# A change to a kernel

A Trainium2 kernel in raw Bass. Each change is traced through the code before it is run; then its result is given, and at the end why.

## The inputs

From the reference program:

~~~python
kernel_name = 'mk_decoder_postln_d2_seqx_r8_5b4922'
~~~

The reference program's inputs, by name, type and shape:

~~~text
x: float32 [8, 128, 256]
ctx_2048: float32 [8, 128, 256]
mask_BxSxS2_ff0: float32 [8, 128, 128]
L0_attn_Wq: float32 [256, 256]
L0_attn_bq: float32 [256]
L0_attn_Wk: float32 [256, 256]
L0_attn_bk: float32 [256]
L0_attn_Wv: float32 [256, 256]
L0_attn_bv: float32 [256]
L0_attn_Wo: float32 [256, 256]
L0_attn_bo: float32 [256]
L0_attn_alibi_slopes: float32 [16]
L0_xattn_ssm_kernel: float32 [16, 256]
L0_xattn_D: float32 [16]
L0_ffn_router_w: float32 [256, 8]
L0_ffn_router_b: float32 [8]
L0_ffn_expert_w: float32 [8, 256, 256]
L0_ffn_expert_b: float32 [8, 256]
L0_ffn_out_w: float32 [256, 256]
L0_ffn_out_b: float32 [256]
L1_attn_Wq: float32 [256, 256]
L1_attn_Wk: float32 [256, 256]
L1_attn_Wv: float32 [256, 256]
L1_attn_Wo: float32 [256, 256]
L1_attn_gamma: float32 [16]
L1_attn_beta: float32 [16]
L1_xattn_wq: float32 [256, 256]
L1_xattn_bq: float32 [256]
L1_xattn_wk: float32 [256, 256]
L1_xattn_bk: float32 [256]
L1_xattn_wv: float32 [256, 256]
L1_xattn_bv: float32 [256]
L1_xattn_wo: float32 [256, 256]
L1_xattn_bo: float32 [256]
L1_ffn_w_gate: float32 [1024, 256]
L1_ffn_w_up: float32 [1024, 256]
L1_ffn_w_down: float32 [256, 1024]
~~~

## The kernel

This version passes the check below. Parts that the changes do not touch are left out, as marked.

~~~python
from contextlib import ExitStack
import concourse.bass as bass
from concourse import mybir
F32 = mybir.dt.float32
BF16 = mybir.dt.bfloat16
ALU = mybir.AluOpType
ACT = mybir.ActivationFunctionType
AX = mybir.AxisListType
B, S, D = 8, 128, 256
H, HD = 16, 16
PAD = 32
LANES, GROUPS = 4, 4
KC = D // 128
MH, MD = 16, 8
E = 8
FF = 1024
FC = FF // 128
LN_EPS = 1e-5
Q_EPS = 1e-8
ACT_EPS = 1e-5
ROUND = 1.5 * 2.0 ** 23
A, MIX, MOE, LIN, CROSS, FFN = range(6)
ATT = {A: 0, LIN: 1, CROSS: 2}
STG = {A: 0, MOE: 1, LIN: 2}
SEMAPHORES = """
# ... lines 26 to 38 left out
LOADS = "x x_rest const a a_small ctx toep moe moe_small moe_bias lin cross mask ffn0 ffn1 ffn2".split()
def loop(eng, visit, first):
    with eng.Fori(first // 2, B // 2) as t:
        visit(2 * t, 0)
        visit(2 * t + 1, 1)
OPEN, REST = "open", "rest"
HEADS, RESIDUAL = "heads", "residual"
def join(tail, last, head, first, after=None, order=None):
# ... lines 47 to 60 left out
def at(s, skew):
    e = s - skew
    return e if not isinstance(s, int) or 0 <= e < B else None
def half_of(n, j):
    return 2 * n - 1 + j
def past(e, first):
    return not isinstance(e, int) or e >= first
def build(nc, t_in, out):
    st = ExitStack()
    with st:
        def sb(name, shape, dt=F32):
            return st.enter_context(nc.sbuf_tensor(name, shape, dt))
        def psum(name, shape, dt=F32):
            return st.enter_context(nc.psum_tensor(name, shape, dt))
# ... lines 75 to 116 left out
        c_swb = sb("c_swb", [128, 2, D])
# ... lines 118 to 159 left out
        sx = sb("sx", [128, 2])
# ... lines 161 to 185 left out
        expert_h = big[:, :, 0:2048].rearrange("p r (q n) -> p r q n", q=E // 2)
        q_sc = big[:, 1, 2048:2560].rearrange("p (r n) -> p r n", r=2)
        o8 = big[:, 1, 2560:3072].rearrange("p (r n) -> p r n", r=2)
        c_diag = shared[:, 0:512].rearrange("p (j n) -> p j n", j=2 * KC)
# ... lines 190 to 203 left out
        g0 = psum("g0", [128, 512])
        g1 = psum("g1", [128, 512])
        g2 = psum("g2", [128, 512])
        g3 = psum("g3", [128, 512])
        m = {n: st.enter_context(nc.semaphore(n)) for n in SEMAPHORES}
        load = {n: st.enter_context(nc.semaphore("load_" + n)) for n in LOADS}
        block = st.enter_context(nc.Block())
        def entry(t, b):
            return t[:, b, :] if isinstance(b, int) else t[:, bass.ds(b, 1), :]
        def heads(ap):
            return ap.rearrange("p (h d) -> p h d", d=HD)
        def half(ap):
            return ap.bitcast(BF16)
        @block.sync
        def _(sp):
            def get(dst, name, group):
                sp.dma_start(dst, t_in[name]).then_inc(load[group], 16)
# ... lines 221 to 246 left out
            get(beta[:, :], "beta", "lin")
            get(c_raw[:, :, :, :], "c_raw", "cross")
            get(c_wk[:, :, :], "c_wk", "cross")
            get(c_wv[:, :, :], "c_wv", "cross")
            get(c_bias[:, :, :], "c_bias", "cross")
            get(mask_sb[:, :, :], "mask", "mask")
            get(had[:, :, :], "had", "mask")
# ... lines 254 to 263 left out
        def _(pe):
            def turn(dst, src, idm, n=KC):
                for c in range(n):
                    last = pe.transpose(dst[:, c * 128:(c + 1) * 128], src[:, c * 128:(c + 1) * 128], idm[:, :])
                return last
            def product(dst, lhs_t, w):
                n = w.shape[1]
                for c in range(n):
                    last = pe.matmul(dst, lhs_t[:, c * 128:(c + 1) * 128], w[:, c, :], start=(c == 0), stop=(c == n - 1))
                return last
            def attention(layer, base, stage_base):
                cross = layer == CROSS
                idm = ident_h if cross else ident
                def weighted_sum(v, vp, halves=(0, 1)):
                    w = probs_t if cross else probs[:, vp, :]
                    pe.wait_ge(m["v"], base + (min(v + 2, B) if isinstance(v, int) else v + 2))
                    for j in halves:
                        if cross:
                            pe.wait_ge(m["pt"], half_of(v + 1, j))
                        else:
                            pe.wait_ge(m["probs"], half_of(base + v + 1, j))
                        for g in range(GROUPS):
                            for i in (2 * j, 2 * j + 1):
                                last = pe.matmul(g2[32 * i:32 * i + 32, g * S:(g + 1) * S], v_aug[:, vp, LANES * g + i, :],
                                                 w[:, i * 512 + g * S:i * 512 + (g + 1) * S], start=True, stop=True)
                    if j == 1:
                        last.then_inc(m["pv"], 1)
                def project(f, p):
                    if cross:
                        pe.wait_ge(m["xt"], base + f + 1)
                        product(g1[:, 0:D], xi_t[:, p, :], c_wint[:, 0, :, :]).then_inc(m["qk_ps"], 1)
                    else:
                        pe.wait_ge(m["xt"], base + f + 1)
                        product(g1[:, :], x_t[:, p, :], (a_wqk if layer == A else l_wqk)[:, :, :]).then_inc(m["qk_ps"], 1)
                def project_keys(f, p):
                    pe.wait_ge(m["ctx_staged"], f + 1)
                    product(g1[:, D:2 * D], ctx_s[:, p, :, :].rearrange("p c s -> p (c s)"), c_wk[:, :, :])
                def project_values(f, p):
                    if cross:
                        if isinstance(f, int) and f == 0:
                            pe.wait_ge(m["pv_sb"], base)
                        ctx = ctx_s[:, p, :, :].rearrange("p c s -> p (c s)")
                        product(g2[:, 0:D], ctx, c_wv[:, :, :]).then_inc(m["v_ps"], 1)
                    else:
                        product(g2[:, 0:D], x_t[:, p, :], (a_wv if layer == A else l_wv)[:, :, :]).then_inc(m["v_ps"], 1)
                def turn_sums(z, p):
                    if layer > A or past(z, 1):
                        pe.wait_ge(m["ln_sum"], layer * B + z)
                    pe.wait_ge(m["pv_sb"], base + z + 1)
                    turn(g3, o_sum[:, p, :], ident, GROUPS).then_inc(m["sum_ps"], 1)
                def turn_heads(z, p):
                    if cross:
                        pe.wait_ge(m["o_int"], z + 1)
                        turn(half(g3[:, 0:128]), oi[:, p, :], idm).then_inc(m["ot_ps"], 1)
                    else:
                        pe.wait_ge(m["o_n"], base + z + 1)
                        turn(g3, o_n[:, p, :], idm).then_inc(m["ot_ps"], 1)
                def output(z, p):
                    pe.wait_ge(m["ot"], base + z + 1)
                    if cross:
                        product(g3[:, D:2 * D], oi_t[:, p, :], c_wint[:, 1, :, :]).then_inc(m["out_ps"], 1)
                    else:
                        product(g3[:, D:2 * D], o_t[:, p, :], (a_wo if layer == A else l_wo)[:, :, :]).then_inc(m["out_ps"], 1)
                def turn_qk(f, p):
                    n = base + f + 1
                    pe.wait_ge(m["q_pad"], n)
                    turn(g0, q_pad[:, p, :, :].rearrange("p h d -> p (h d)"), ident, GROUPS).then_inc(m["qt_ps"], 1)
                    pe.wait_ge(m["k_pad"], n)
                    turn(g1, k_pad[:, p, :, :].rearrange("p h d -> p (h d)"), ident, GROUPS).then_inc(m["kt_ps"], 1)
                def score(f, v, p):
                    n = base + f + 1
                    pe.wait_ge(m["qt"], n)
                    pe.wait_ge(m["kt"], n)
                    rows = HD + 2 if layer == A else HD
                    for j in range(2):
                        if cross and v is not None:
                            pe.wait_ge(m["pt"], half_of(v + 1, j))
                        elif cross:
                            pe.wait_ge(m["scores_read"], 4 * B)
                        elif past(f, 1):
                            pe.wait_ge(m["scores_read"], half_of(n - 1, j))
                        elif layer == LIN:
                            pe.wait_ge(m["gelu"], E // 2 * B)
                        for g in range(GROUPS):
                            for i in (2 * j, 2 * j + 1):
                                lane = slice(32 * i, 32 * i + rows)
                                k, q = k_t[lane, p, g * S:(g + 1) * S], q_t[lane, p, g * S:(g + 1) * S]
                                a, b = (q, k) if cross else (k, q)
                                last = pe.matmul(sc[:, i, g * S:(g + 1) * S], a, b, start=True, stop=True)
                        last.then_inc(m["scores"], 1)
                def turn_weights(v, vp):
                    for j in range(2):
                        pe.wait_ge(m["cross_exped"], half_of(v + 1, j))
                        for i in (2 * j, 2 * j + 1):
                            last = turn(sc[:, i, :], probs[:, vp, i * 512:(i + 1) * 512], ident, GROUPS)
                        last.then_inc(m["pt_ps"], 1)
                def visit(s, p, part=None):
                    f, v, z = at(s, 0), at(s, 1), at(s, 2)
                    if f is not None and part != REST:
                        if cross:
                            pe.wait_ge(m["x_int"], f + 1)
                            turn(half(g0[:, 0:128]), xi[:, p, :], idm).then_inc(m["xt_ps"], 1)
                            project_keys(f, p)
                        else:
                            pe.wait_ge(m["x_staged"], stage_base + f + 1)
                            turn(g0, xs[:, p, :], idm).then_inc(m["xt_ps"], 1)
                    if z is not None and part != REST:
                        turn_sums(z, p)
                    if f is not None and part != REST:
                        project(f, p)
                        if layer == LIN:
                            project_values(f, p)
                    if part == OPEN:
                        return
                    if layer == A and z is not None:
                        turn_heads(z, p)
                    if f is not None and layer != LIN:
                        project_values(f, p)
                    if layer == LIN and z is not None:
                        turn_heads(z, p)
                    if layer == LIN and v is not None:
                        weighted_sum(v, 1 - p, (0,))
                    if z is not None and not cross:
                        output(z, p)
                    if cross and f is None and z is not None:
                        turn_heads(z, p)
                        output(z, p)
                    if f is not None:
                        turn_qk(f, p)
                    if layer == LIN and v is not None:
                        weighted_sum(v, 1 - p, (1,))
                    if layer == A and v is not None:
                        weighted_sum(v, 1 - p)
                    if cross and v is not None:
                        turn_weights(v, 1 - p)
                    if cross and f is not None and z is not None:
                        turn_heads(z, p)
                        output(z, p)
                    if f is not None:
                        score(f, v, p)
                    if cross and v is not None:
                        weighted_sum(v, 1 - p)
                return visit
            pe.wait_ge(load["const"], 48)
            pe.wait_ge(load["a"], 48)
            visit_a = attention(A, 0, 0)
            join(None, 0, visit_a, 2)
            loop(pe, visit_a, 2)
            def cross_weights():
                pe.wait_ge(m["w_int"], 1)
                for w in range(2):
                    for ic in range(KC):
                        for oc in range(KC):
                            at_col = (w * KC + ic) * D + oc * 128
                            last = pe.transpose(half(g0[:, :])[:, at_col:at_col + 128],
                                                c_int[:, w, oc, ic * 128:(ic + 1) * 128], ident_h[:, :])
                last.then_inc(m["w_int_ps"], 1)
                for j in range(2 * KC):
                    last = pe.matmul(g1[:, j * 128:(j + 1) * 128], ones[:, :], c_diag[:, j, :], start=True, stop=True)
                last.then_inc(m["w_scale_ps"], 1)
            visit_a(B, 0)
            visit_a(B + 1, 1)
            def convolve(h):
                pe.wait_ge(m["kv"], KC * (h + 1))
                if h >= 2:
                    pe.wait_ge(m["y_q"], KC * (h - 1))
                r = h % 2
                pe.matmul(sc[:, 2 * r, :], toep[:, h, 0:128], kv[:, r, 0, :], start=True, stop=True).then_inc(m["y_ps"], 1)
                pe.matmul(sc[:, 2 * r + 1, :], toep[:, h, 128:256], kv[:, r, 0, :], start=True, stop=False)
                pe.matmul(sc[:, 2 * r + 1, :], toep[:, h, 0:128], kv[:, r, 1, :], start=False, stop=True).then_inc(m["y_ps"], 1)
            pe.wait_ge(m["toep_ready"], 2)
            pe.wait_ge(m["scores_read"], 2 * B)
            for b in range(B):
                if b == B - 1:
                    convolve(0)
                pe.wait_ge(m["x"], b + 1)
                if b >= 2:
                    pe.wait_ge(m["mix_xt"], b - 1)
                turn((g0, g1)[b % 2], x_res[:, b, :], ident).then_inc(m["mix_xt_ps"], 1)
            convolve(1)
            pe.wait_ge(m["mix_xt"], B)
# ... lines 445 to 454 left out
            def visit_moe(s, p):
# ... lines 456 to 464 left out
                if f is not None:
                    pe.wait_ge(m["moe_xt"], f + 1)
                    product(g1[:, 0:E], x_t[:, p, :], router_w[:, :, :]).then_inc(m["logits"], 1)
                    for q in range(E // 2):
                        if past(f, 1):
# ... lines 470 to 480 left out
            def moe_out(z, p):
                if past(z, 1):
                    pe.wait_ge(m["ln_sum"], MOE * B + z)
                pe.wait_ge(m["moe_ot"], z + 1)
                product(g3[:, 0:D], o_t[:, p, :], out_w[:, :, :]).then_inc(m["moe_out_ps"], 1)
# ... lines 486 to 499 left out
            def rotated(v, p, j):
                if isinstance(v, int) and v == 0 and j == 1:
                    pe.wait_ge(m["ln_sum"], FFN * B)
                if past(v, 1):
                    pe.wait_ge(m["had_sb"], half_of(v, j))
                for q in range(2):
                    dst = (g2, g3)[j][:, q * 256:(q + 1) * 256]
                    lo, hi = (f_ht[:, p, c * 128:(c + 1) * 128] for c in (2 * j + q, 2 * j + q + 4))
                    pe.matmul(dst, lo, had[:, 0:2, :], start=True, stop=False)
                    last = pe.matmul(dst, hi, had[:, 1:3, :], start=False, stop=True)
                last.then_inc(m["had_ps"], 1)
            def visit_ffn(s, p, part=None):
                f, v, z = at(s, 0), at(s, 1), at(s, 2)
                if v is not None:
# ... lines 514 to 516 left out
                    for j in range(2):
                        turn((g0, g1)[j], f_h[:, 1 - p, j * 512:(j + 1) * 512], ident, FC // 2).then_inc(m["ht_ps"], 1)
                    pe.wait_ge(m["ht"], half_of(v + 1, 0))
                if f is not None and part != REST:
                    pe.wait_ge(m["x_int"], B + f + 1)
                    turn(half(g0[:, 0:128]), xi[:, p, :], ident_h).then_inc(m["ffn_xt_ps"], 1)
                if part == OPEN:
                    return
                if v is not None:
# ... lines 526 to 542 left out
                if z is not None:
                    pe.wait_ge(m["z_int"], z + 1)
                    turn(half(g1[:, :]), f_zi[:, p, :], ident_h, FC).then_inc(m["zt_ps"], 1)
                    pe.wait_ge(m["zt"], z + 1)
                    product(g0[:, D:2 * D], f_zt[:, p, :], f_down[:, :, :]).then_inc(m["ffn_out_ps"], 1)
            visit_cross(B, 0)
            visit_ffn(0, 0, OPEN)
            visit_cross(B + 1, 1, OPEN)
            visit_ffn(0, 0, REST)
            visit_cross(B + 1, 1, REST)
            pe.wait_ge(load["mask"], 32)
            visit_ffn(1, 1)
# ... lines 555 to 557 left out
        def _(act):
            def attention(layer, base):
                def banks(j):
                    return sc[:, 2 * j:2 * j + 2, :].rearrange("p i n -> p (i n)")
                def weights(p, j):
                    return probs[:, p, j * 1024:(j + 1) * 1024]
                def summed(v, vp):
                    act.wait_ge(m["pv"], base + v + 1)
                    act.activation(o_sum[:, vp, :], g2[:, :], ACT.Copy).then_inc(m["pv_sb"], 1)
                def turned(n, p):
                    act.wait_ge(m["qt_ps"], n)
                    act.activation(q_t[:, p, :], g0[:, :], ACT.Copy).then_inc(m["qt"], 1)
                    act.wait_ge(m["kt_ps"], n)
                    act.activation(k_t[:, p, :], g1[:, :], ACT.Copy).then_inc(m["kt"], 1)
                def visit(s, p, part=None):
                    f, v = at(s, 0), at(s, 1)
                    n = base + f + 1 if f is not None else None
                    if layer == CROSS:
                        if f is not None and part != REST:
                            act.wait_ge(m["xt_ps"], n)
                            act.activation(xi_t[:, p, :], half(g0[:, 0:128]), ACT.Copy).then_inc(m["xt"], 1)
                        if v is not None and part != REST:
                            for j in range(2):
                                act.wait_ge(m["maxed"], half_of(v + 1, j))
                                for h in range(j * H // 2, (j + 1) * H // 2):
                                    w = probs[:, 1 - p, h * S:(h + 1) * S]
                                    last = act.activation(w, w, ACT.Exp, bias=mx[:, 1 - p, h:h + 1])
                                last.then_inc(m["cross_exped"], 1)
                        if part == OPEN:
                            return
                        if f is not None:
                            turned(n, p)
                        if v is not None:
                            for j in range(2):
                                act.wait_ge(m["pt_ps"], half_of(v + 1, j))
                                act.activation(probs_t[:, j * 1024:(j + 1) * 1024], banks(j), ACT.Copy).then_inc(m["pt"], 1)
                        if v is not None:
                            summed(v, 1 - p)
                        return
                    if layer == LIN and f is not None:
                        act.wait_ge(m["qk_c"], f + 1)
                        act.activation(qk_sq[:, p, :], qk_c[:, p, :], ACT.Square).then_inc(m["qk_sq"], 1)
                        act.wait_ge(m["qk_var"], f + 1)
                        act.activation(qk_sd[:, p, :], qk_var[:, p, :], ACT.Sqrt, scale=1.0 / HD, bias=eps_col[:, :])\
                           .then_inc(m["qk_sd"], 1)
                    if f is not None:
                        turned(n, p)
                    if v is not None:
                        summed(v, 1 - p)
                    if f is not None:
                        for j in range(2):
                            act.wait_ge(m["scores"], half_of(n, j))
                            if layer == A:
                                act.activation(weights(p, j), banks(j), ACT.Tanh, scale=1.0 / (30.0 * HD ** 0.5))\
                                   .then_inc(m["scores_read"], 1)
                                act.wait_ge(m["scores_read"], half_of(n, j))
                                act.activation(weights(p, j), weights(p, j), ACT.Exp, scale=30.0).then_inc(m["exped"], 1)
                            else:
                                act.activation(weights(p, j), banks(j), ACT.Square, scale=HD ** -0.5).then_inc(m["scores_read"], 1)
# ... lines 617 to 627 left out
            act.wait_ge(m["w_scale_ps"], 1)
            act.activation(c_swb[:, :, :].rearrange("p w n -> p (w n)"), g1[:, :], ACT.Copy).then_inc(m["cross_ready"], 1)
            def visit_moe(s, p):
                f = at(s, 0)
                if f is not None:
                    for q in range(E // 2):
                        act.wait_ge(m["h_ps"], 4 * f + q + 1)
                        act.activation(expert_h[:, p, q, :], sc[:, q, :], ACT.Gelu_apprx_tanh).then_inc(m["gelu"], 1)
# ... lines 636 to 643 left out
            def rotated(v, p, j):
                act.wait_ge(m["had_ps"], half_of(v + 1, j))
                act.activation(f_w[:, p, j * 512:(j + 1) * 512], (g2, g3)[j][:, :], ACT.Copy).then_inc(m["had_sb"], 1)
            def visit_ffn(s, p):
                f, v, z = at(s, 0), at(s, 1), at(s, 2)
                if v is not None:
                    for j in range(2):
                        act.wait_ge(m["ht_ps"], half_of(v + 1, j))
                        act.activation(f_ht[:, 1 - p, j * 512:(j + 1) * 512], (g0, g1)[j][:, :], ACT.Copy).then_inc(m["ht"], 1)
                if f is not None:
                    act.wait_ge(m["ffn_xt_ps"], f + 1)
# ... lines 655 to 663 left out
                if z is not None:
                    act.wait_ge(m["zt_ps"], z + 1)
                    act.activation(f_zt[:, p, :], half(g1[:, :]), ACT.Copy).then_inc(m["zt"], 1)
            join(visit_cross, B, visit_ffn, 2)
            loop(act, visit_ffn, 2)
            join(visit_ffn, B + 1, None, 0)
        @block.gpsimd
        def _(pool):
# ... lines 672 to 675 left out
            pool.wait_ge(m["const_ready"], 4)
            def power(dst, base, exponent, done):
                pool.tensor_tensor(dst, base, exponent, ALU.pow).then_inc(done, 1)
            def norms(layer, skew, bias=None):
                def visit(s, p, part=None):
                    if part == REST:
                        return
                    f, z = at(s, 0), at(s, skew)
                    zp = (p + skew) % 2
                    if layer == MOE and f is not None:
                        pool.wait_ge(m["gate_shift"], f + 1)
                        power(ge[:, p, :], euler[:, :], gs[:, p, :], m["gate_exp"])
                    if layer == CROSS and f is not None:
                        if past(f, 2):
                            pool.wait_ge(m["v_ps"], 2 * B + f - 1)
                            pool.sem_inc(m["ctx_free"], 1)
                        src = ctx_t[:, :, f, :] if isinstance(f, int) else ctx_t[:, :, bass.ds(f, 1), :]
                        pool.tensor_copy(ctx_s[:, p, :, :], src).then_inc(m["ctx_staged"], 1)
                    if z is not None:
                        if bias is not None:
                            pool.tensor_tensor(xb[:, zp, :], entry(x_res, z), bias, ALU.add).then_inc(m["xb"], 1)
                        n = layer * B + z + 1
                        pool.wait_ge(m["ln_var"], n)
                        power(rstd[:, zp:zp + 1], veps[:, zp:zp + 1], neghalf[:, 0:1], m["ln_rstd"])
                return visit
            def products(h):
                ch = slice(MD * h, MD * (h + 1))
                if h >= 2:
                    pool.wait_ge(m["y_ps"], 2 * (h - 1))
                for c in range(KC):
                    k = ctx_t[:, c, :, ch]
                    pool.tensor_tensor(kv[:, h % 2, c, :].rearrange("p (b i j) -> p b i j", b=B, i=MD),
                                       k.unsqueeze(3).to_broadcast([128, B, MD, MD]),
                                       k.unsqueeze(2).to_broadcast([128, B, MD, MD]), ALU.mult).then_inc(m["kv"], 1)
# ... lines 710 to 739 left out
            def ternary_total(first, last):
                ks = slice(first, last + 1)
                pool.wait_ge(m["ffn_abs"], last + 1)
                pool.partition_all_reduce(f_total[:, ks], f_abs[:, ks], 128, bass.bass_isa.ReduceOp.add).then_inc(m["ffn_total"], 1)
            join(visit_moe, B + 1, visit_lin, 2)
            ternary_total(0, 1)
            loop(pool, visit_lin, 2)
            pool.wait_ge(load["cross"], 64)
            visit_cross = norms(CROSS, 3, c_bias[:, 3, :])
            def after(k):
                if k == 1:
                    pool.wait_ge(m["x"], CROSS * B)
                    ternary_total(2, 2)
# ... lines 753 to 759 left out
        def _(dve):
            def stage(layer, b, p):
                if layer > A:
                    dve.wait_ge(m["x"], (layer - 1) * B + b + 1)
                elif isinstance(b, int) and b == 1:
                    dve.wait_ge(load["x_rest"], 16)
                dve.tensor_scalar(xs[:, p, :], entry(x_res, b), 1.0, None, ALU.mult).then_inc(m["x_staged"], 1)
            def to_integers(src, big8, dst, scalar, factor, lo, hi, clip, add, done, n):
                dve.tensor_scalar(big8, src, scalar, factor, ALU.mult, ALU.mult).then_inc(clip, 1)
                dve.wait_ge(clip, n)
                dve.tensor_scalar(big8, big8, lo, hi, ALU.max, ALU.min).then_inc(add, 1)
                dve.wait_ge(add, n)
                dve.tensor_scalar(dst, big8, ROUND, -ROUND, ALU.add, ALU.add).then_inc(done, 1)
            def int8_scale(am, s, p, done):
                dve.tensor_scalar(s[:, p:p + 1], am[:, p:p + 1], 1.0 / 127.0, Q_EPS, ALU.mult, ALU.max).then_inc(done, 1)
            def norm_stats(n, p):
                dve.wait_ge(m["ln_sum"], n)
                dve.bn_stats(stats[:, p, :], y[:, p, :]).then_inc(m["ln_stats"], 1)
                dve.wait_ge(m["ln_stats"], n)
                dve.sem_inc(m["hold"], 1)
                dve.bn_aggr(mv[:, p, :], stats[:, p, :]).then_inc(m["ln_mv"], 1)
                dve.wait_ge(m["ln_mv"], n)
                dve.tensor_scalar(veps[:, p:p + 1], mv[:, p, 1:2], LN_EPS, None, ALU.add).then_inc(m["ln_var"], 1)
            def norm_apply(b, n, p):
                dve.wait_ge(m["ln_rstd"], n)
                dve.tensor_scalar(entry(x_res, b), y[:, p, :], mv[:, p, 0:1], rstd[:, p:p + 1],
                                  ALU.subtract, ALU.mult).then_inc(m["x"], 1)
            def attention(layer, base):
                bias = c_bias if layer == CROSS else a_bias
                def causal(p, j):
                    w = probs[:, p, j * 1024:(j + 1) * 1024].rearrange("p (h s) -> p h s", s=S)
                    dve.tensor_tensor(w, w, keep[:, :].unsqueeze(1).to_broadcast([128, H // 2, S]), ALU.mult).then_inc(m["probs"], 1)
                def normalise(z, p):
                    n = base + z + 1
                    dve.wait_ge(m["sum_ps"], n)
                    weighted = g3[:, :].rearrange("p (h d) -> p h d", d=PAD)
# ... lines 796 to 804 left out
                def values(f, p):
                    dve.wait_ge(m["v_ps"], base + f + 1)
                    dst = v_aug[:, p, :, 0:HD]
                    if layer == LIN:
                        dve.tensor_copy(dst, heads(g2[:, 0:D])).then_inc(m["v"], 1)
                    else:
                        dve.tensor_tensor(dst, heads(g2[:, 0:D]), heads(bias[:, 2, :]), ALU.add).then_inc(m["v"], 1)
                def keys(p):
                    dve.tensor_tensor(k_pad[:, p, :, 0:HD], heads(g1[:, D:2 * D]), heads(bias[:, 1, :]), ALU.add).then_inc(m["k_pad"], 1)
                def queries(p):
                    dve.tensor_tensor(q_pad[:, p, :, 0:HD], heads(g1[:, 0:D]), heads(bias[:, 0, :]), ALU.add).then_inc(m["q_pad"], 1)
                def heads_out(z, p):
                    dve.wait_ge(m["ot_ps"], base + z + 1)
                    dve.tensor_copy(o_t[:, p, :], g3[:, 0:D]).then_inc(m["ot"], 1)
                def visit_cross(s, p, part=None):
                    f, v, z, o = at(s, 0), at(s, 1), at(s, 2), at(s, 3)
                    op = 1 - p
                    if o is not None:
                        no = layer * B + o + 1
                        dve.wait_ge(m["out_ps"], base + o + 1)
                        dve.scalar_tensor_tensor(y[:, op, :], g3[:, D:2 * D], so[:, op:op + 1], c_swb[:, 1, :], ALU.mult, ALU.mult)\
                           .then_inc(m["out_scaled"], 1)
                    f_in = f if part != REST else None
                    if f_in is not None:
                        x, n = entry(x_res, f), f + 1
# ... lines 830 to 832 left out
                    if o is not None:
                        dve.wait_ge(m["out_scaled"], o + 1)
                        dve.wait_ge(m["xb"], 2 * B + o + 1)
                        dve.tensor_tensor(y[:, op, :], y[:, op, :], xb[:, op, :], ALU.add).then_inc(m["ln_sum"], 1)
                    if f_in is not None:
                        dve.wait_ge(m["x_amax"], n)
                        int8_scale(amax, sx, p, m["x_scale"])
                    if o is not None:
                        dve.wait_ge(m["ln_sum"], no)
                        dve.bn_stats(stats[:, op, :], y[:, op, :]).then_inc(m["ln_stats"], 1)
                    if f_in is not None:
                        dve.wait_ge(m["x_scale"], n)
                        dve.reciprocal(rx[:, p:p + 1], sx[:, p:p + 1]).then_inc(m["x_rec"], 1)
                    if o is not None:
                        dve.wait_ge(m["ln_stats"], no)
                        dve.sem_inc(m["hold"], 1)
                        dve.bn_aggr(mv[:, op, :], stats[:, op, :]).then_inc(m["ln_mv"], 1)
                    if f_in is not None:
                        dve.wait_ge(m["x_rec"], n)
                        dve.tensor_scalar(x8[:, p, :], x, rx[:, p:p + 1], 1.0, ALU.mult, ALU.mult).then_inc(m["x_clip"], 1)
                    if o is not None:
                        dve.wait_ge(m["ln_mv"], no)
                        dve.tensor_scalar(veps[:, op:op + 1], mv[:, op, 1:2], LN_EPS, None, ALU.add).then_inc(m["ln_var"], 1)
                    if f_in is not None:
                        dve.wait_ge(m["x_clip"], n)
                        dve.tensor_scalar(x8[:, p, :], x8[:, p, :], -127.0, 127.0, ALU.max, ALU.min).then_inc(m["x_add"], 1)
                        dve.wait_ge(m["x_add"], n)
                        dve.tensor_scalar(xi[:, p, :], x8[:, p, :], ROUND, -ROUND, ALU.add, ALU.add).then_inc(m["x_int"], 1)
                    if v is not None and part != REST:
                        rows = mask_sb[:, v, :].unsqueeze(1) if isinstance(v, int) else mask_sb[:, bass.ds(v, 1), :]
                        for j in range(2):
                            w = probs[:, op, j * 1024:(j + 1) * 1024].rearrange("p (h s) -> p h s", s=S)
                            dve.wait_ge(m["scores"], half_of(base + v + 1, j))
                            dve.scalar_tensor_tensor(w, sc[:, 2 * j:2 * j + 2, :].rearrange("p i (g s) -> p (i g) s", s=S), HD ** -0.5,
                                                     rows.to_broadcast([128, H // 2, S]), ALU.mult, ALU.add).then_inc(m["masked"], 1)
                            dve.wait_ge(m["masked"], half_of(v + 1, j))
                            dve.tensor_reduce(mx[:, op, j * H // 2:(j + 1) * H // 2], w, AX.X, ALU.max, negate=True)\
                               .then_inc(m["maxed"], 1)
                    if part == OPEN:
                        return
                    if o is not None:
                        norm_apply(o, no, op)
                    if z is not None:
                        nz = base + z + 1
                        weighted = g3[:, :].rearrange("p (h d) -> p h d", d=PAD)
                        dve.wait_ge(m["sum_ps"], nz)
                        dve.reciprocal(rec[:, p, :], weighted[:, :, HD]).then_inc(m["rec"], 1)
                    if f is not None:
                        dve.wait_ge(m["qk_ps"], base + f + 1)
                        dve.scalar_tensor_tensor(q_sc[:, p, :], g1[:, 0:D], sx[:, p:p + 1], c_swb[:, 0, :], ALU.mult, ALU.mult)\
                           .then_inc(m["q_scaled"], 1)
                        keys(p)
                        dve.wait_ge(m["q_scaled"], f + 1)
                        dve.tensor_tensor(q_pad[:, p, :, 0:HD], heads(q_sc[:, p, :]), heads(bias[:, 0, :]), ALU.add).then_inc(m["q_pad"], 1)
                    if z is not None:
                        dve.wait_ge(m["rec"], nz)
                        dve.tensor_tensor(heads(o_n[:, p, :]), weighted[:, :, 0:HD],
                                          rec[:, p, :].unsqueeze(2).to_broadcast([128, H, HD]), ALU.mult).then_inc(m["o_n"], 1)
                    if f is not None:
                        values(f, p)
                    if z is not None:
                        dve.wait_ge(m["o_n"], nz)
                        dve.tensor_reduce(oamax[:, p:p + 1], o_n[:, p, :], AX.X, ALU.max, apply_absolute_value=True).then_inc(m["o_amax"], 1)
                        dve.wait_ge(m["o_amax"], z + 1)
                        int8_scale(oamax, so, p, m["o_scale"])
                    if z is not None:
                        dve.wait_ge(m["o_scale"], z + 1)
                        dve.reciprocal(ro[:, p:p + 1], so[:, p:p + 1]).then_inc(m["o_rec"], 1)
                        dve.wait_ge(m["o_rec"], z + 1)
                        to_integers(o_n[:, p, :], o8[:, p, :], oi[:, p, :], ro[:, p:p + 1], 1.0, -127.0, 127.0,
                                    m["o_clip"], m["o_add"], m["o_int"], z + 1)
                        dve.wait_ge(m["ot_ps"], nz)
                        dve.tensor_copy(oi_t[:, p, :], half(g3[:, 0:128])).then_inc(m["ot"], 1)
                def residual(z, p):
                    nz = layer * B + z + 1
                    dve.wait_ge(m["out_ps"], base + z + 1)
                    if layer == A:
                        dve.wait_ge(m["xb"], z + 1)
                        dve.tensor_tensor(y[:, p, :], g3[:, D:2 * D], xb[:, p, :], ALU.add).then_inc(m["ln_sum"], 1)
                    else:
                        dve.tensor_tensor(y[:, p, :], g3[:, D:2 * D], entry(x_res, z), ALU.add).then_inc(m["ln_sum"], 1)
                    norm_stats(nz, p)
                    norm_apply(z, nz, p)
                def visit(s, p, part=None):
                    f, v, z = at(s, 0), at(s, 1), at(s, 2)
                    if part == RESIDUAL:
                        residual(z, p)
                        return
                    probs_ready = m["exped" if layer == A else "scores_read"]
                    n = base + f + 1 if f is not None else None
                    if f is not None and part != REST:
                        stage(layer, f, p)
                        dve.wait_ge(m["xt_ps"], n)
                        dve.tensor_copy(x_t[:, p, :], g0[:, 0:D]).then_inc(m["xt"], 1)
                    if part == OPEN:
                        return
                    if z is not None:
                        normalise(z, p)
                    if v is not None:
                        dve.wait_ge(probs_ready, half_of(base + v + 1, 0))
                        causal(1 - p, 0)
                        if layer == LIN:
                            dve.wait_ge(probs_ready, half_of(base + v + 1, 1))
                            causal(1 - p, 1)
                    if f is not None:
                        dve.wait_ge(m["qk_ps"], n)
                        if layer == A:
                            queries(p)
                            keys(p)
                        else:
                            groups = qk_c[:, p, :].rearrange("p (g d) -> p g d", d=HD)
                            dve.tensor_tensor(groups, g1[:, :].rearrange("p (g d) -> p g d", d=HD),
                                              beta[:, :].unsqueeze(1).to_broadcast([128, 2 * H, HD]), ALU.add).then_inc(m["qk_c"], 1)
                    if f is not None and layer == LIN:
                        values(f, p)
                    if z is not None:
                        heads_out(z, p)
                    if f is not None:
                        if layer == A:
                            values(f, p)
                        else:
                            dve.wait_ge(m["qk_sq"], f + 1)
                            dve.tensor_reduce(qk_var[:, p, :], qk_sq[:, p, :].rearrange("p (g d) -> p g d", d=HD), AX.X, ALU.add)\
                               .then_inc(m["qk_var"], 1)
                    if f is not None and layer == LIN:
                        dve.wait_ge(m["qk_sd"], f + 1)
                        dve.reciprocal(qk_rstd[:, p, :], qk_sd[:, p, :]).then_inc(m["qk_rstd"], 1)
                        dve.wait_ge(m["qk_rstd"], f + 1)
                        for j, (dst, done) in enumerate(((q_pad, m["q_pad"]), (k_pad, m["k_pad"]))):
                            dve.tensor_tensor(dst[:, p, :, 0:HD], heads(qk_c[:, p, j * D:(j + 1) * D]),
                                              qk_rstd[:, p, j * H:(j + 1) * H].unsqueeze(2).to_broadcast([128, H, HD]),
                                              ALU.mult).then_inc(done, 1)
                    if v is not None and layer == A:
                        dve.wait_ge(probs_ready, half_of(base + v + 1, 1))
                        causal(1 - p, 1)
                    if z is not None and part != HEADS:
                        residual(z, p)
                return visit_cross if layer == CROSS else visit
# ... lines 971 to 982 left out
            def bias_parts():
                dve.wait_ge(load["moe_bias"], 48)
                dve.tensor_copy(row_sel_h[:, :, :], row_sel[:, :, :]).then_inc(m["bias_parts"], 1)
                for k in range(2):
                    dve.tensor_copy(moe_part, moe_b).then_inc(m["bias_parts"], 1)
                    dve.wait_ge(m["bias_parts"], 2 * k + 2)
                    dve.scalar_tensor_tensor(moe_b, moe_part, part_sel[:, k:k + 1], moe_b, ALU.mult, ALU.add).then_inc(m["bias_parts"], 1)
                    dve.wait_ge(m["bias_parts"], 2 * k + 3)
                dve.tensor_copy(moe_b3[:, :], moe_b).then_inc(m["bias_parts"], 1)
            def feature_map_weights():
                dve.wait_ge(load["lin"], 80)
                W = l_wqk[:, :, :].rearrange("p c (g d) -> p (c g) d", d=HD)
                G = KC * 2 * H
# ... lines 996 to 1005 left out
            def cross_scales():
                dve.wait_ge(load["cross"], 64)
                rows = c_raw[:, :, :, :].rearrange("p w c n -> p (w c) n")
                dve.tensor_reduce(c_sw[:, :], rows, AX.X, ALU.max, apply_absolute_value=True).then_inc(m["cross_prep"], 1)
                dve.wait_ge(m["cross_prep"], 1)
                dve.tensor_scalar(c_sw[:, :], c_sw[:, :], 1.0 / 127.0, Q_EPS, ALU.mult, ALU.max).then_inc(m["cross_prep"], 1)
                dve.wait_ge(m["cross_prep"], 2)
                dve.reciprocal(c_rw[:, :], c_sw[:, :]).then_inc(m["cross_prep"], 1)
                dve.wait_ge(m["cross_prep"], 3)
                for j in range(2 * KC):
                    dve.tensor_scalar(rows[:, j, :], rows[:, j, :], c_rw[:, j:j + 1], None, ALU.mult).then_inc(m["cross_prep"], 1)
                    dve.tensor_scalar(c_diag[:, j, :], ident[:, :], c_sw[:, j:j + 1], None, ALU.mult).then_inc(m["cross_prep"], 1)
            def cross_integers():
                rows = c_raw[:, :, :, :].rearrange("p w c n -> p (w c) n")
                ints = c_int[:, :, :, :].rearrange("p w c n -> p (w c) n")
                dve.wait_ge(m["cross_prep"], 11)
                dve.tensor_scalar(rows, rows, -127.0, 127.0, ALU.max, ALU.min).then_inc(m["cross_prep"], 1)
                dve.wait_ge(m["cross_prep"], 12)
                dve.tensor_scalar(ints, rows, ROUND, -ROUND, ALU.add, ALU.add).then_inc(m["w_int"], 1)
            dve.wait_ge(load["x"], 16)
            visit_a = attention(A, 0)
            def after(k):
                if k == 0:
                    bias_parts()
                elif k == 2:
                    feature_map_weights()
                elif k == 3:
                    cross_scales()
            join(None, 0, visit_a, 4, after)
            loop(dve, visit_a, 4)
            def after(k):
                if k == 0:
                    cross_integers()
# ... lines 1039 to 1067 left out
            def mixed_out(j):
                for b in range(j * B // 2, (j + 1) * B // 2):
                    dve.wait_ge(m["ln_rstd"], n0 + (j + 1) * B // 2)
                    dve.tensor_scalar(x_res[:, b, :], x_res[:, b, :], mix_mv[:, b, 0:1], mix_rstd[:, b:b + 1],
                                      ALU.subtract, ALU.mult).then_inc(m["x"], 1)
            mixed_out(0)
            def likeliest(f, p):
                n = f + 1
                rows, cols = (gl[:, p, :].unsqueeze(a).to_broadcast([128, E, E]) for a in (2, 1))
                dve.wait_ge(m["logits"], n)
                dve.tensor_tensor(gl[:, p, :], g1[:, 0:E], router_b[:, :], ALU.add).then_inc(m["gate_logits"], 1)
                dve.wait_ge(m["gate_logits"], n)
                dve.tensor_reduce(gm[:, p:p + 1], gl[:, p, :], AX.X, ALU.max).then_inc(m["gate_max"], 1)
# ... lines 1081 to 1090 left out
            def weigh(f, p):
                n = f + 1
                dve.wait_ge(m["gate_rank"], n)
                dve.wait_ge(m["gate_exp"], n)
                dve.scalar_tensor_tensor(gtop[:, p, :], grank[:, :], 1.5, ge[:, p, :], ALU.is_lt, ALU.mult).then_inc(m["gate_top"], 1)
                dve.wait_ge(m["gate_top"], n)
                dve.tensor_reduce(gtot[:, p:p + 1], gtop[:, p, :], AX.X, ALU.add).then_inc(m["gate_total"], 1)
                dve.wait_ge(m["gate_total"], n)
                dve.reciprocal(grec[:, p:p + 1], gtot[:, p:p + 1]).then_inc(m["gate_rec"], 1)
                dve.wait_ge(m["gate_rec"], n)
                dve.tensor_scalar(gates[:, p, :], gtop[:, p, :], grec[:, p:p + 1], None, ALU.mult).then_inc(m["gates"], 1)
            def gated_sum(f, p, q):
                dve.wait_ge(m["gelu"], 4 * f + q + 1)
                for j in range(2):
                    e = 2 * q + j
                    src = expert_h[:, p, q, j * D:(j + 1) * D]
                    if e == 0:
                        dve.tensor_scalar(o_n[:, p, :], src, gates[:, p, 0:1], None, ALU.mult).then_inc(m["moe_acc"], 1)
                    else:
                        dve.wait_ge(m["moe_acc"], E * f + e)
                        dve.scalar_tensor_tensor(o_n[:, p, :], src, gates[:, p, e:e + 1], o_n[:, p, :],
                                                 ALU.mult, ALU.add).then_inc(m["moe_acc"], 1)
# ... lines 1113 to 1141 left out
            def after(k):
                if k == 0:
                    mixed_out(1)
            join(None, 0, visit_moe, 2, after)
            loop(dve, visit_moe, 2)
            def ternary_sum(k):
                dve.wait_ge(load[f"ffn{k}"], 16)
                dve.tensor_reduce(f_abs[:, k:k + 1], w_stage[:, 2048 * (k % 2):2048 * (k % 2 + 1)], AX.X, ALU.add,
                                  apply_absolute_value=True).then_inc(m["ffn_abs"], 1)
            def ternary_scale(first, last, n):
                ks = slice(first, last + 1)
                dve.wait_ge(m["ffn_total"], n)
                dve.tensor_scalar(f_mean[:, ks], f_total[:, ks], 1.0 / (D * FF), ACT_EPS, ALU.mult, ALU.max).then_inc(m["ffn_mean"], 1)
                dve.wait_ge(m["ffn_mean"], n)
                dve.reciprocal(f_inv[:, ks], f_mean[:, ks]).then_inc(m["ffn_inv"], 1)
                for k in range(first, last + 1):
                    dve.tensor_scalar(f_fac[:, k:k + 1], f_mean[:, k:k + 1], 1.0 / (4096.0 if k == 1 else 128.0), None, ALU.mult)\
                       .then_inc(m["ffn_fac"], 1)
                dve.wait_ge(m["ffn_inv"], n)
            def ternary(k):
                src = w_stage[:, 2048 * (k % 2):2048 * (k % 2 + 1)]
                dst = w_tern[:, 2048 * k:2048 * (k + 1)]
                dve.tensor_scalar(src, src, f_inv[:, k:k + 1], -1.0, ALU.mult, ALU.max).then_inc(m["ffn_low"], 1)
                dve.wait_ge(m["ffn_low"], k + 1)
                dve.tensor_scalar(src, src, 1.0, ROUND, ALU.min, ALU.add).then_inc(m["ffn_high"], 1)
                dve.wait_ge(m["ffn_high"], k + 1)
                dve.tensor_scalar(dst, src, ROUND, None, ALU.subtract).then_inc(m["ffn_ready"], 1)
            def after(k):
                if k < 2:
                    ternary_sum(k)
                elif k == 2:
                    ternary_scale(0, 1, 1)
                    ternary(0)
                elif k == 3:
                    ternary(1)
# ... lines 1177 to 1208 left out
            def rotate(z, p):
# ... lines 1210 to 1228 left out
                to_integers(zz, u, f_zi[:, p, :], c[:, 7:8], 128.0, -128.0, 127.0, m["z_clip"], m["z_add"], m["z_int"], n)
            def visit_ffn(s, p, part=None):
                f, v, z, o = at(s, 0), at(s, 1), at(s, 2), at(s, 3)
                if f is not None and part != REST:
# ... lines 1233 to 1264 left out
def kernel(**inputs):
# ... lines 1266 to 1268 left out
    def arr(name):
        return np.asarray(inputs[name])
    def rows_in(w):
        return w.T.reshape(-1, 128, w.shape[0]).transpose(1, 0, 2)
    def on_all(*vs):
        return np.stack([np.broadcast_to(v, (128,) + v.shape) for v in vs], 1)
# ... lines 1275 to 1280 left out
    data = {
# ... lines 1282 to 1309 left out
        "part_sel": np.tile(np.array([[0, 0], [-1, 0], [-1, -1]]), (E // 2, 1)),
# ... lines 1311 to 1313 left out
    for name, v in data.items():
        v = np.ascontiguousarray(v, np.float32)
        arrays["in_" + name] = v
        aps[name] = nc.dram_tensor("in_" + name, v.shape, F32, kind="ExternalInput").ap()
    out = nc.dram_tensor("out_0_dram", (B, S, D), F32, kind="ExternalOutput").ap()
# ... lines 1319 to 1321 left out
~~~

## The check

Each version is built for the chip and then run in the instruction-level simulator with its race detector on. The run must end, and the outputs must be finite and agree with the reference within bounds. A version can fail by a data race, a semaphore race, a deadlock, NaN or inf, wrong values, a read of memory that it has not written, or a refusal by the build. The simulator fills memory that was never written with NaN and refuses most reads of bytes that still belong to an earlier tile. The race detector takes semaphore waits and drains, with what follows from them, as order. Queue order serves between TensorE's matmuls and transposes, except in the row-tile case below; on another engine it does not order a compute instruction's write after an earlier compute instruction's read, whatever the distance. It also counts as data races, when nothing orders them, two engines on one PSUM bank and 32-partition quadrant, reads included; two matmuls from different row tiles of one tiling mode into one bank and quadrant; and two Pool instructions in which different Q7 cores both read or both write the same 16 partitions, the cores being counted from each operand's start partition. A wait on an engine's compute instruction covers its earlier compute instructions. Most reads of SBUF or PSUM bytes last written under another tensor's name are refused, padding included.

## Change 1, to the kernel above

~~~diff
--- before.py
+++ after.py
@@ -351,10 +351,12 @@
                                 a, b = (q, k) if cross else (k, q)
                                 last = pe.matmul(sc[:, i, g * S:(g + 1) * S], a, b, start=True, stop=True)
                         last.then_inc(m["scores"], 1)
-                def turn_weights(v, vp):
+                def turn_weights(v, vp, between=None):
                     for j in range(2):
                         pe.wait_ge(m["cross_exped"], half_of(v + 1, j))
                         for i in (2 * j, 2 * j + 1):
+                            if i == 3 and between is not None:
+                                between()
                             last = turn(sc[:, i, :], probs[:, vp, i * 512:(i + 1) * 512], ident, GROUPS)
                         last.then_inc(m["pt_ps"], 1)
                 def visit(s, p, part=None):
@@ -367,12 +369,14 @@
                         else:
                             pe.wait_ge(m["x_staged"], stage_base + f + 1)
                             turn(g0, xs[:, p, :], idm).then_inc(m["xt_ps"], 1)
-                    if z is not None and part != REST:
+                    if z is not None and part != REST and not cross:
                         turn_sums(z, p)
                     if f is not None and part != REST:
                         project(f, p)
                         if layer == LIN:
                             project_values(f, p)
+                    if z is not None and part != REST and cross:
+                        turn_sums(z, p)
                     if part == OPEN:
                         return
                     if layer == A and z is not None:
@@ -394,10 +398,10 @@
                         weighted_sum(v, 1 - p, (1,))
                     if layer == A and v is not None:
                         weighted_sum(v, 1 - p)
+                    both = cross and f is not None and z is not None
                     if cross and v is not None:
-                        turn_weights(v, 1 - p)
-                    if cross and f is not None and z is not None:
-                        turn_heads(z, p)
+                        turn_weights(v, 1 - p, (lambda: turn_heads(z, p)) if both else None)
+                    if both:
                         output(z, p)
                     if f is not None:
                         score(f, v, p)
@@ -872,16 +876,17 @@
                         return
                     if o is not None:
                         norm_apply(o, no, op)
+                    if f is not None:
+                        dve.wait_ge(m["qk_ps"], base + f + 1)
+                        dve.scalar_tensor_tensor(q_sc[:, p, :], g1[:, 0:D], sx[:, p:p + 1], c_swb[:, 0, :], ALU.mult, ALU.mult)\
+                           .then_inc(m["q_scaled"], 1)
+                        keys(p)
                     if z is not None:
                         nz = base + z + 1
                         weighted = g3[:, :].rearrange("p (h d) -> p h d", d=PAD)
                         dve.wait_ge(m["sum_ps"], nz)
                         dve.reciprocal(rec[:, p, :], weighted[:, :, HD]).then_inc(m["rec"], 1)
                     if f is not None:
-                        dve.wait_ge(m["qk_ps"], base + f + 1)
-                        dve.scalar_tensor_tensor(q_sc[:, p, :], g1[:, 0:D], sx[:, p:p + 1], c_swb[:, 0, :], ALU.mult, ALU.mult)\
-                           .then_inc(m["q_scaled"], 1)
-                        keys(p)
                         dve.wait_ge(m["q_scaled"], f + 1)
                         dve.tensor_tensor(q_pad[:, p, :, 0:HD], heads(q_sc[:, p, :]), heads(bias[:, 0, :]), ALU.add).then_inc(m["q_pad"], 1)
                     if z is not None:
~~~

### Trace

1. The hunks, in order.
 - `turn_weights` takes `between` and calls it before the transposes for `i == 3` (`sc` banks 2 and 3 belong to j=1; `pt_ps`).
 - In PE `visit`, `turn_sums` for the cross layer moves from before `project` to after it (`g3`, `g1`, `qk_ps`, `sum_ps`, waits on `ln_sum` and `pv_sb`).
 - `turn_heads` moves from after `turn_weights` into its middle when f and z both exist (`g3[:, 0:128]`, `oi`, `ot_ps`, wait on `o_int`). `output` stays after `turn_weights`.
 - In DVE `visit_cross`, the wait on `qk_ps`, the `q_sc` product and `keys(p)` move ahead of the wait on `sum_ps` and the `rec` reciprocal.

2. Construction of the callback. For j=0, i runs over 0, 1; for j=1, over 2, 3, so `between()` runs exactly once. Its lambda uses `z` and `p` of the same visit and is called at once. `last` is assigned after it, so `last.then_inc(m["pt_ps"], 1)` sits on the i=3 transpose. For s=0 and 1, z is None; for s=8 and 9, f is None; there `both` is false. At s=8 and 9 the branch `if cross and f is None and z is not None` still issues `turn_heads` and `output`. Each z from 0 to 7 gets one `ot_ps`: z 0..5 from the middle (s=2..7), z 6 and 7 from the f-None branch.

3. Does `project` lose an order it took from `turn_sums`? `project` writes `g1[:, 0:D]`. The preceding `project_keys` already wrote `g1[:, D:2D]` before `turn_sums`, so the bank was already taken in the passing order. At s=2 the last reader of `g1` is the ACT copy to `k_t` for f=1. PE `score` for f=1 held `pe.wait_ge(m["kt"], n)`, and the DVE reads of `g1` for f=1 preceded `k_pad`, on which `turn_qk` waited. The operand `xi_t[:, p]` is covered by `pe.wait_ge(m["xt"], base + f + 1)`. Nothing is lost.

4. Does `project_values` lose its guard on `g2`? It overwrites what ACT `summed` reads. At s=2, z=0, `turn_sums` waits `pv_sb >= base + 1`, which is the copy of v=0 done in visit 1. `turn_sums` still precedes `project_values(f, p)`, which comes after the OPEN return. For f=0 the explicit wait `pe.wait_ge(m["pv_sb"], base)` stands; at f=1 no cross sum exists yet. At s=7, z=5, the wait is base+6 and `g2` was last read for v=5. The guard remains.

5. `turn_sums` writes all of `g3`. The earlier reader is DVE's `scalar_tensor_tensor(y[:, op, :], g3[:, D:2 * D], ...)` for o=z-1. At s=3, z=1, PE waits `ln_sum >= CROSS*B + 1`, raised by the add for o=0, itself behind `out_scaled`. The late position only delays this write.

6. Can the swapped waits form a cycle? At s=2, DVE stops on `qk_ps` for f=2. PE raises it after `x_int` (DVE, earlier in the visit), `ctx_staged` (Pool, whose printed wait at f=2 is for `v_ps >= 2B+1`, the values of f=0) and `xt` (ACT's first act of the visit). None needs `rec` or `sum_ps`. Then PE reaches `turn_sums`, whose `ln_sum` comes from DVE's part before the OPEN return and whose `pv_sb` comes from ACT's visit 1. DVE then passes `sum_ps`. There is no cycle there.

7. Are the moved DVE operations ordered? `keys(p)` reads `g1[:, D:2D]` from `project_keys`, issued before the matmul carrying `qk_ps`. The Trainium skill, in "TensorE: Matmul & The Clock Gate", states that matmuls complete in program order, so the wait covers it. The `q_sc[:, p]` write must follow the `q_pad` read of f-2: PE passed `q_pad` for f-2 and f-1 before raising `qk_ps` for f, so the wait carries that order without `sum_ps`. The `k_pad[:, p]` write must follow PE's transpose of f-2, earlier on PE than `qk_ps` for f. Both hold.

8. Is there a PSUM conflict while DVE reads `g1`? After `project`, PE writes `g3`, then `g2`, then `g0` after `q_pad`; it returns to `g1` only behind `pe.wait_ge(m["k_pad"], n)`. `k_pad` is raised by `keys`, later on DVE than the `q_sc` product. ACT reads `g1` only behind `kt_ps`. No two engines meet in the bank.

9. `rec[:, p]` and `o_n[:, p]`: the reuse from z-2 is still behind `sum_ps`, since PE waited on `o_int` for z-2 in an earlier visit and DVE's reads preceded it. `o_n` still waits on `rec`, and its name `weighted` is assigned before use.

10. Does the early `turn_heads` hit a reader of `g3`? It waits `o_int >= z + 1`. DVE's reads of `g3` for this z are the reciprocal and the `o_n` product; `o_n`, `o_amax`, `o_scale`, `o_rec`, `o_clip` and `o_add` all lie between the product and `o_int`. So `g3` is idle. Its bank differs from those of `sc`, so clearing written-bits there harms nothing; the neighbouring transposes do not accumulate. `oi[:, p]` is written by the instruction that raises `o_int`.

11. Can the wait inside `turn_weights` deadlock? At s=2 PE has i=0, 1 done with `pt_ps` raised for j=0, i=2 issued, and stops on `o_int >= 1`. DVE's route to it needs `ln_rstd` when o exists (Pool, from `ln_var` before the OPEN return), `qk_ps`, `sum_ps` and `v_ps`, all raised earlier on PE. It needs neither `pt`, the second `pt_ps` nor `scores` of this visit. ACT meanwhile needs only `qt_ps`, `kt_ps` and the first `pt_ps`, then waits. After `o_int` PE raises `ot_ps`, then the second `pt_ps`; DVE copies `oi_t` and raises `ot`, letting `output` run. A middle trip, s=5 with z=3, differs in counts and in that o=2 exists.

12. `sc` bank 3: i=3 is transposed later but still behind `cross_exped` for j=1, which follows the masked reads. ACT's `banks(1)` copy waits the second `pt_ps`, and `score` waits `pt` for each half. `output` writes `g3[:, D:2D]` only after `ot`, so the `oi_t` read has ended.

13. Joins: `visit_cross(B + 1, 1, OPEN)` still issues `turn_sums` for z=7 with f None, then returns; the REST half issues heads and output. At s=0 and 1 z is None, so the entry join sees no change in PE or DVE. The lines of `join` and part of `visit_cross` are left out and are not needed for these orders.

14. Weighing: no fault follows from the printed lines. The riskiest new access is the `turn_heads` write to `g3` amid the weight transposes, closed by `pe.wait_ge(m["o_int"], z + 1)`; the `g2` overwrite stays closed by the `pv_sb` wait in the moved `turn_sums`. The forecast is that the version passes.

Verdict before the run: it passes the check (chance of passing: 94 in 100).

### Result

The version passed the check.

## Why change 1 passed

A near version deadlocked:

~~~text
DeadlockException: Deadlock detected!
simulate(): machine quiescent with 35 timeline(s) still parked — deadlock:
  core 0 I-1839: parked on SemWait { wait: SyncWait { sync_type: semaphore, id: 138, ant_name: Some("qk_var"), wait_mode: sem_ge_imm, wait_value: Some(1), wait_reg: None }, receive_overhead_ns: 8 }
  core 0 I-2298: parked on SemWait { wait: SyncWait { sync_type: semaphore, id: 127, ant_name: Some("ln_var"), wait_mode: sem_ge_imm, wait_value: Some(23), wait_reg: None }, receive_overhead_ns: 35 }
[cut]
~~~

From that version to this one:

~~~diff
--- before.py
+++ after.py
@@ -374,8 +374,8 @@
                     if f is not None and part != REST:
                         project(f, p)
+                        if layer == LIN:
+                            project_values(f, p)
                     if z is not None and part != REST and cross:
                         turn_sums(z, p)
-                        if layer == LIN:
-                            project_values(f, p)
                     if part == OPEN:
                         return
~~~

PE's `visit` serves A, LIN and CROSS, and the change moves `turn_sums` to after `project` for the cross layer only. The easiest break is around that moved call. `if layer == LIN:` with `project_values(f, p)` must stay under `if f is not None and part != REST:`.

The near version nested it under `... and cross`. `layer == LIN` could then never hold, and the later call is guarded by `layer != LIN`, so LIN issued no value product and no `v_ps`. In `values`, DVE waits for `v_ps` at `base + f + 1` before it reaches the `qk_var` reduction. The message fits: a wait for `qk_var` at 1 is parked, likely ACT's for f=0. A wait for `ln_var` at 23 is parked too. Since 2·8+6+1=23, it is likely Pool's for MOE z=6, stranded behind the same DVE stall. The cut list does not show the `v_ps` wait, and `join` is left out, so that last link is likely only.

In cross, the moved order holds because `turn_sums` still waits on `pv_sb` before `project_values` overwrites `g2`. The early `turn_heads` waits on `o_int`, which follows DVE's reads of `g3` for that z. The rule, from the code, is that every wait needs an increment that is reached without it.

The trace in hindsight. The forecast was right. Steps 6 and 11 decided it: they follow DVE's new wait on `qk_ps` and PE's wait on `o_int` inside `turn_weights` and find no cycle. Step 4 keeps the `g2` guard in cross. One clause of step 6 is false, without effect on the forecast: at s=2 the `ln_sum` that `turn_sums` waits for is `CROSS * B`, which the LIN layer's last residual raises; only from s=3 does it come from the part of DVE's `visit_cross` before the OPEN return. That wait still needs neither `rec` nor `sum_ps` of the visit, so no cycle follows.

One gap remains: no step checks that LIN still issues `project_values` beside the edited conditions, the very spot where the near version hung. The pass settles the doubts of steps 6 and 11 about deadlock, and those of steps 8 and 10 about bank conflicts, in the simulator only; a chip was not run. Step 13 leaves `join` unseen and rests on the printed `OPEN` and `REST` calls.

To carry over. When a call is moved by layer inside a function that several layers share, check for each layer that every product whose semaphore another engine waits on is still issued once per entry, and that nested conditions can hold together.
